# A change to a kernel

A Trainium2 kernel in raw Bass. Each change is traced through the code before it is run; then its result is given, and at the end why.

## The inputs

From the reference program:

~~~python
kernel_name = 'mk_conv_preact_d2_conv_nchw8_r2_1a1ac5'
~~~

The reference program's inputs, by name, type and shape:

~~~text
x: float32 [2, 8, 256, 512]
L0_conv_Wq: float32 [8, 256, 256]
L0_conv_bq: float32 [8, 256]
L0_conv_q_conv_w: float32 [8, 8, 1, 7]
L0_conv_q_conv_b: float32 [8]
L0_conv_Wk: float32 [8, 256, 256]
L0_conv_bk: float32 [8, 256]
L0_conv_k_conv_w: float32 [8, 8, 1, 7]
L0_conv_k_conv_b: float32 [8]
L0_conv_Wv: float32 [8, 256, 256]
L0_conv_bv: float32 [8, 256]
L0_conv_v_conv_w: float32 [8, 8, 1, 7]
L0_conv_v_conv_b: float32 [8]
L0_conv_Wo: float32 [8, 256, 256]
L0_conv_bo: float32 [8, 256]
L0_conv_o_conv_w: float32 [8, 8, 1, 1]
L0_conv_o_conv_b: float32 [8]
L1_conv_weight: float32 [8, 8, 3, 3]
L1_conv_bias: float32 [8]
~~~

## The kernel

This version passes the check below. Parts that the changes do not touch are left out, as marked.

~~~python
import math
from contextlib import ExitStack
import numpy as np
import concourse.bass as bass
from concourse import mybir
FP32 = mybir.dt.float32
BF16 = mybir.dt.bfloat16
ALU = mybir.AluOpType
ACT = mybir.ActivationFunctionType
AX = mybir.AxisListType
B, C, F, W = 2, 8, 256, 512
P = 128
HEADS = 8
DH = F // HEADS
GROUPS = 4
CPG = C // GROUPS
FH = F // P
QKV = 3 * F
TAPS = 7
PAD = TAPS // 2
# ... lines 21 to 27 stand in the diff
OR = KR - 3
BLOCKS = -(-F // OR)
def sphere_taps():
    polar = np.linspace(1.0 / (2 * F), 1.0 - 1.0 / (2 * F), F) * np.pi
    sin_p, cos_p = np.sin(polar), np.cos(polar)
    scale = np.pi / F
    taps = [dict() for _ in range(F)]
    for ky in range(3):
        for kx in range(3):
            dx, dy = (kx - 1) * scale, (ky - 1) * scale
            radial, height = sin_p + cos_p * dy, -cos_p + sin_p * dy
            shift = np.arctan2(dx, radial) / (2 * np.pi) * W
            row = np.arctan2(np.sqrt(radial ** 2 + dx ** 2), -height) / np.pi * F - 0.5
            for h in range(F):
                y0, x0 = int(np.floor(row[h])), int(np.floor(shift[h]))
                wy, wx = row[h] - y0, shift[h] - x0
                for yy, cy in ((y0, 1 - wy), (y0 + 1, wy)):
                    for xx, cx in ((x0, 1 - wx), (x0 + 1, wx)):
                        at = taps[h].setdefault((min(max(yy, 0), F - 1), xx), {})
                        at[(ky, kx)] = at.get((ky, kx), 0.0) + cy * cx
    return taps
def sphere_plan():
    taps = sphere_taps()
    blocks, entries = [], []
    for i in range(BLOCKS):
        h0, n = OR * i, min(OR, F - OR * i)
        used = [(h, at, k) for h in range(h0, h0 + n) for at, k in taps[h].items()]
        r0 = min(min(at[0] for _, at, _ in used), F - KR)
        assert max(at[0] for _, at, _ in used) < r0 + KR
        shifts = sorted({at[1] for _, at, _ in used})
        blocks.append((h0, n, r0, shifts, len(entries)))
        for s in shifts:
            coef = np.zeros((3, 3, KR, OR))
# ... lines 61 to 64 left out
            entries.append(coef)
    e = np.stack(entries, 3)
    side = e[[0, 2]].reshape(2 * 3 * KR, -1)
    centre = e[1].reshape(3 * KR, -1)
    return blocks, np.concatenate([side, np.zeros((P - 6 * KR, side.shape[1]))]).astype(np.float32), \
        np.concatenate([centre, np.zeros((P - 3 * KR, side.shape[1]))]).astype(np.float32)
SPHERE_BLOCKS, SPHERE_SIDE, SPHERE_CENTRE = sphere_plan()
ENTRIES = SPHERE_SIDE.shape[1] // OR
CHUNK = 36
CHUNKS = -(-ENTRIES // CHUNK)
SPHERE_SIDE, SPHERE_CENTRE = (np.pad(a, ((0, 0), (0, (CHUNKS * CHUNK - ENTRIES) * OR))) for a in (SPHERE_SIDE, SPHERE_CENTRE))
def sphere_runs():
    runs = []
    for i, (h0, n, r0, shifts, _) in enumerate(SPHERE_BLOCKS):
        j = runs[-1][0] if runs else None
        if runs and (n, h0 - r0, shifts) == (SPHERE_BLOCKS[j][1], SPHERE_BLOCKS[j][0] - SPHERE_BLOCKS[j][2], SPHERE_BLOCKS[j][3]):
            runs[-1] = (j, runs[-1][1] + 1)
        else:
            runs.append((i, 1))
    return runs
SPHERE_RUNS = sphere_runs()
MAX_SHIFT = max(max(abs(s) for s in blk[3]) for blk in SPHERE_BLOCKS)
PAD_L = max(-min(min(blk[3]) for blk in SPHERE_BLOCKS), 0)
PAD_R = max(max(blk[3]) for blk in SPHERE_BLOCKS)
# ... lines 89 to 100 stand in the diff
    part = np.arange(P)
    same_group = (part[:, None] % C // CPG == part[None, :] % C // CPG) / float(P // C * CPG)
    slot = np.zeros((P, KR), np.float32)
    slot[part, part % KR] = 1.0
    return {
        "ident": np.eye(P, dtype=np.float32),
        "cos": cos, "sin": sin,
        "same_group": same_group.astype(np.float32),
        "slot": slot,
        "side": SPHERE_SIDE, "centre": SPHERE_CENTRE,
    }
def allocators(nc, ctx):
    def sb(name, shape, dt=FP32):
        return ctx.enter_context(nc.sbuf_tensor(name, shape, dt))
    def ps(name, shape):
        return ctx.enter_context(nc.psum_tensor(name, shape, FP32))
    def sem(name):
        return ctx.enter_context(nc.semaphore(name))
    return sb, ps, sem
def used(n):
    return not isinstance(n, int) or n > 0
def primed(engine, sems, n):
    for s in sems:
        engine.sem_inc(s, n)
def project(nc, T, Y):
    with ExitStack() as ctx:
        sb, ps, sem = allocators(nc, ctx)
# ... lines 128 to 142 left out
        zero = sb("p_zero", [2 * PAD * C, QKV])
        w = [sb(f"p_w{s}", [P, FH, QKV]) for s in range(2)]
        wh = [sb(f"p_wh{s}", [P, FH, QKV], BF16) for s in range(2)]
        wl = [sb(f"p_wl{s}", [P, FH, QKV], BF16) for s in range(2)]
        bias = [sb(f"p_bias{s}", [P, 2, QKV // 2]) for s in range(2)]
        WT = W // P
        y = [sb(f"p_y{s}", [P, 2, QKV // 2]) for s in range(WT)]
        acc = [ps(f"p_acc{s}", [P, 2, 512]) for s in range(WT)]
# ... lines 151 to 166 left out
        acc_full = [sem(f"p_acc_full{s}") for s in range(2)]
# ... lines 168 to 172 left out
        def _(sp):
            primed(sp, y_out, 1)
            for k, (b, g) in enumerate(ORDER):
                t0 = (b * C + g * CPG) * FH
                sp.dma_start(x[:, t0:t0 + GT, :],
                             T["x"][b, g * CPG:(g + 1) * CPG].rearrange("c (f p) w -> p (c f) w", p=P)).then_inc(x_in[k], 16)
            sp.wait_ge(zero_set, 1)
            for b in range(B):
                sp.dma_start(Y[b, 0:PAD].rearrange("w c f -> (w c) f"), zero[0:PAD * C]).then_inc(zero_out, 16)
                for r0 in range(PAD + W, YROWS, 2 * PAD):
                    n = min(2 * PAD, YROWS - r0)
                    sp.dma_start(Y[b, r0:r0 + n].rearrange("w c f -> (w c) f"), zero[0:n * C]).then_inc(zero_out, 16)
# ... lines 185 to 195 left out
        def _(act):
            for cc in range(2):
                act.dma_start(w[cc][:], T["w_qkv"][cc].rearrange("(h p) n -> p h n", p=P)).then_inc(w_in[cc], 16)
                act.dma_start(bias[cc][:], T["b_qkv"][cc:cc + 1].rearrange("a (h n) -> a h n", h=2)
                              .broadcast_to([P, 2, QKV // 2])).then_inc(bias_in[cc], 16)
            act.wait_ge(dve, 3)
            nc.scalar.activation(std[:], vare[:], ACT.Sqrt).then_inc(std_ready, 1)
            for k, (b, g) in enumerate(ORDER):
                t0 = (b * C + g * CPG) * FH
                act.wait_ge(normed, k + 1)
                nc.scalar.activation(xh[:, t0:t0 + GT, :], x[:, t0:t0 + GT, :], ACT.Copy).then_inc(x_hi, 1)
            def high_part(i, cc):
                act.wait_ge(w_in[cc], 16 * (i + 1))
                act.wait_ge(acc_full[cc], 1 + i * B * WT)
                nc.scalar.activation(wh[cc][:], w[cc][:], ACT.Copy).then_inc(wh_done, 1)
            for cc in range(2):
                high_part(0, cc)
            with act.Fori(1, C // 2) as i:
                for cc in range(2):
                    act.wait_ge(w_split, 2 * i + cc - 1)
                    act.dma_start(w[cc][:], T["w_qkv"][bass.ds(2 * i + cc, 1)].rearrange("a (h p) n -> p (a h) n", p=P)).then_inc(w_in[cc], 16)
                    act.wait_ge(y_ready[WT - 1], 1 + B * (2 * i + cc - 1))
                    act.dma_start(bias[cc][:], T["b_qkv"][bass.ds(2 * i + cc, 1)].rearrange("a (h n) -> a h n", h=2)
                                  .broadcast_to([P, 2, QKV // 2])).then_inc(bias_in[cc], 16)
                    high_part(i, cc)
        @block.gpsimd
        def _(pool):
            nc.gpsimd.memset(ones[:], 1.0 / P).then_inc(ones_set, 1)
            nc.gpsimd.memset(zero[:], 0.0).then_inc(zero_set, 1)
            with pool.Fori(0, C // 2) as i:
                for cc in range(2):
                    pool.wait_ge(wh_done, 2 * i + cc + 1)
                    nc.gpsimd.tensor_tensor(wl[cc][:], w[cc][:], wh[cc][:], ALU.subtract).then_inc(w_split, 1)
        @block.vector
        def _(v):
# ... lines 231 to 241 left out
            nc.vector.tensor_tensor(dev[:], mv[:, :, 0], acc[WT - 1][:, 0, 0:B * GROUPS], ALU.subtract).then_inc(group_stats, 1)
            v.wait_ge(group_stats, B * GROUPS + 1)
            nc.vector.tensor_tensor(dev2[:], dev[:], dev[:], ALU.mult).then_inc(group_stats, 1)
# ... lines 245 to 247 left out
            nc.vector.tensor_scalar(vare[:], var[:], 1e-5, None, ALU.add).then_inc(dve, 1)
# ... lines 249 to 251 left out
            nc.vector.scalar_tensor_tensor(shift[:], mean[:], -1.0, rstd[:], ALU.mult, ALU.mult).then_inc(dve, 1)
            v.wait_ge(dve, 5)
            for k, (b, g) in enumerate(ORDER):
                t0, kg = (b * C + g * CPG) * FH, b * GROUPS + g
                nc.vector.tensor_scalar(x[:, t0:t0 + GT, :], x[:, t0:t0 + GT, :], rstd[:, kg:kg + 1], shift[:, kg:kg + 1],
                                        ALU.mult, ALU.add).then_inc(normed, 1)
            for k, (b, g) in enumerate(ORDER):
                t0 = (b * C + g * CPG) * FH
                v.wait_ge(x_hi, k + 1)
                nc.vector.tensor_tensor(xl[:, t0:t0 + GT, :], x[:, t0:t0 + GT, :], xh[:, t0:t0 + GT, :], ALU.subtract).then_inc(x_lo, 1)
            with v.Fori(0, C // 2) as i:
                for cc in range(2):
                    v.wait_ge(bias_in[cc], 16 * (i + 1))
                    for b in range(B):
                        for t in range(WT):
                            n = (i * 2 + cc) * B + b
                            v.wait_ge(acc_full[cc], 1 + (i * B + b) * WT + t + 1)
                            v.wait_ge(y_out[t], 1 + 16 * n)
                            nc.vector.tensor_tensor(y[t][:], acc[t][:, :, 0:QKV // 2], bias[cc][:], ALU.add).then_inc(y_ready[t], 1)
        @block.tensor
        def _(pe):
            primed(pe, acc_full, 1)
# ... lines 274 to 279 left out
            with pe.Fori(0, C // 2) as i:
                for cc in range(2):
                    pe.wait_ge(w_split, 2 * i + cc + 1)
                    for b in range(B):
                        pe.wait_ge(x_lo, i * 2 + b + 1)
                        for t in range(WT):
                            n = (i * 2 + cc) * B + b
                            pe.wait_ge(y_ready[t], 1 + n)
                            for half in range(2):
                                cols = slice(half * (QKV // 2), (half + 1) * (QKV // 2))
                                for fh in range(FH):
                                    tile = bass.ds(i * (2 * FH) + (b * C + cc) * FH + fh, 1)
                                    hi = xh[:, tile, t * P:(t + 1) * P].rearrange("p a n -> p (a n)")
                                    lo = xl[:, tile, t * P:(t + 1) * P].rearrange("p a n -> p (a n)")
                                    out = acc[t][:, half, 0:QKV // 2]
                                    nc.tensor.matmul(out, hi, wh[cc][:, fh, cols], start=fh == 0, stop=False)
                                    nc.tensor.matmul(out, hi, wl[cc][:, fh, cols], start=False, stop=False)
                                    last = nc.tensor.matmul(out, lo, wh[cc][:, fh, cols], start=False, stop=fh == FH - 1)
                            last.then_inc(acc_full[cc], 1)
def convolve(nc, T, Y, QK, V):
# ... lines 300 to 325 stand in the diff
        rope_done = sem("c_rope_done")
        hi_done = sem("c_hi_done")
# ... lines 328 to 439 stand in the diff
        QT = W // P
        STEPS = HEADS * QT
        CHANNELS = 2
        UNITS = B * CHANNELS
        ITERATIONS = C // CHANNELS
        DV = DH + 1
        KROWS = 3 * DH
        SHIFTED = KROWS + 2
        PROBS = 2
        PARTS = 4
        ident = sb("a_ident", [P, P])
        ident16 = sb("a_ident16", [P, P], BF16)
        o = [sb(f"a_o{s}", [P, QT, F]) for s in range(2)]
        q = [sb(f"a_q{u}", [SHIFTED, HEADS, W], BF16) for u in range(UNITS)]
        k = [sb(f"a_k{u}", [SHIFTED, HEADS, W], BF16) for u in range(UNITS)]
        v = [sb(f"a_v{s}", [P, QT, F]) for s in range(2)]
        vp = [sb(f"a_vp{s}", [P, QT * HEADS, DV + DH], BF16) for s in range(2)]
        wo = [sb(f"a_wo{s}", [P, FH, F]) for s in range(CHANNELS)]
# ... lines 458 to 467 left out
        row = [ps(f"a_row{s}", [P, W]) for s in range(2)]
        col = [ps(f"a_col{s}", [P, W]) for s in range(2)]
        mix = [ps(f"a_mix{s}", [P, QT, DV]) for s in range(2)]
        turned = ps("a_turned", [2 * HEADS, W])
        out = ps("a_out", [P, W])
# ... lines 473 to 508 left out
        def pipeline(engine, ops):
# ... lines 510 to 513 left out
            with engine.Fori(0, ITERATIONS - 1) as i:
# ... lines 515 to 520 left out
                for f in at[t]:
                    f(ITERATIONS - 1)
        def steps(first, emit, kinds=range(QT)):
            return [(STEPS * u + first + t, lambda i, u=u, t=t: emit(i, u, t // QT, t % QT))
                    for u in range(UNITS) for t in range(STEPS) if t % QT in kinds]
        def heads(first, emit):
            return [(STEPS * u + first + QT * h, lambda i, u=u, h=h: emit(i, u, h)) for u in range(UNITS) for h in range(HEADS)]
        def units(first, emit):
            return [(STEPS * u + first, lambda i, u=u: emit(i, u)) for u in range(UNITS)]
        def tails(first, emit, kinds=range(2 * FH)):
            return [(STEPS * u + first + 2 * j, lambda i, u=u, j=j: emit(i, u, j)) for u in range(UNITS) for j in kinds]
        block = ctx.enter_context(nc.Block())
        @block.sync
        def _(sp):
            sp.dma_start(ident[:], T["ident"]).then_inc(const_in, 16)
            def load(i):
                for u in range(UNITS):
# ... lines 538 to 544 stand in the diff
                    if used(unit - 1):
                        sp.wait_ge(v_lo, unit - 1)
                    sp.dma_start(v[u % 2][:], V[s, bass.ds(c, 1), 0:W].rearrange("a (t p) f -> p (a t) f", p=P)).then_inc(v_in[u % 2], 16)
                    if s == B - 1:
                        if used(unit - UNITS + 1):
                            sp.wait_ge(out_kept, 2 * FH * (unit - UNITS + 1))
                        sp.dma_start(wo[u // B][:], T["w_o"][bass.ds(c, 1)].rearrange("a (h p) f -> p (a h) f", p=P)).then_inc(wo_in[u // B], 16)
                        sp.dma_start(bo[u // B][:], T["b_o"][bass.ds(c, 1)].rearrange("a p h -> p (a h)")).then_inc(wo_in[u // B], 16)
            load(0)
            with sp.Fori(1, ITERATIONS) as i:
                load(i)
        @block.tensor
        def _(pe):
            pe.wait_ge(const_in, 16)
            pe.wait_ge(ident16_set, 1)
            pe.wait_ge(ones_set, UNITS)
            def row_scores(i, u, h, qt):
# ... lines 562 to 568 left out
            def turn_max(i, u):
# ... lines 570 to 573 left out
                for qt in range(QT):
                    last = nc.tensor.matmul(turned[:, qt * P:(qt + 1) * P], maxparts[u][:, :, qt], ident16[:], start=True, stop=True)
# ... lines 576 to 584 left out
            def mix_step(i, u, h, qt):
# ... lines 586 to 594 left out
                for kt in range(QT):
                    vpart = vp[u % 2][:, kt * HEADS + h, :]
                    nc.tensor.matmul(mix[h % 2][:, qt, :], ph[h % PARTS][:, kt, at], vpart[:, 0:DV], start=kt == 0, stop=False)
                    nc.tensor.matmul(mix[h % 2][:, qt, 0:DH], ph[h % PARTS][:, kt, at], vpart[:, DV:], start=False, stop=False)
# ... lines 599 to 621 left out
        def _(ve):
# ... lines 623 to 626 left out
            for s in range(2):
                nc.vector.memset(vp[s][:, :, DH:DV], 1.0).then_inc(ones_set, 1)
# ... lines 629 to 632 left out
            def split_max(i, u):
                unit = UNITS * i + u
                high, low = (maxparts[u][:, n * HEADS:(n + 1) * HEADS, :].rearrange("p h t -> p (h t)") for n in range(2))
                ve.wait_ge(max_done, STEPS * (unit + 1))
                nc.vector.tensor_copy(high, negmax[u][:]).then_inc(max_hi, 1)
                ve.wait_ge(max_hi, unit + 1)
                nc.vector.tensor_tensor(low, negmax[u][:], high, ALU.subtract).then_inc(max_split, 1)
# ... lines 640 to 643 left out
            def low_part(i, u, h, kt):
                head = HEADS * (UNITS * i + u) + h
                ve.wait_ge(hi_act, HI_ACT * head + kt + 1)
                nc.vector.tensor_tensor(pl[h % PARTS][:, kt, :], prob[h % PROBS][:, kt, :], ph[h % PARTS][:, kt, :],
                                        ALU.subtract).then_inc(lo_dve, 1)
            def invert(i, u, h):
                ve.wait_ge(mixed, QT * (HEADS * (UNITS * i + u) + h + 1))
                nc.vector.reciprocal(inverse[h % 2][:].unsqueeze(2), mix[h % 2][:, :, DH:DV]).then_inc(inverted, 1)
            def norm(i, u, h):
# ... lines 653 to 656 left out
                nc.vector.tensor_tensor(o[u % 2][:, :, h * DH:(h + 1) * DH], mix[h % 2][:, :, 0:DH],
                                        inverse[h % 2][:].unsqueeze(2).broadcast_to([P, QT, DH]), ALU.mult).then_inc(normed, 1)
# ... lines 659 to 661 left out
        def _(act):
            act.wait_ge(ones_set, UNITS + 2)
            def v_high(i, u):
# ... lines 665 to 668 left out
                nc.scalar.activation(vp[u % 2][:, :, 0:DH], v[u % 2][:].rearrange("p t (h d) -> p (t h) d", d=DH), ACT.Copy).then_inc(v_hi, 1)
            def keep_max(i, u):
                unit = UNITS * i + u
                act.wait_ge(max_turned, unit + 1)
                nc.scalar.activation(maxrows[u][:], turned[:], ACT.Copy).then_inc(max_kept, 1)
# ... lines 674 to 686 left out
            def high_part(i, u, h, kt):
                head = HEADS * (UNITS * i + u) + h
                act.wait_ge(exp_done, QT * head + kt + 1)
                nc.scalar.activation(ph[h % PARTS][:, kt, :], prob[h % PROBS][:, kt, :], ACT.Copy).then_inc(hi_act, 1)
            def keep_out(i, u, j):
                unit = UNITS * i + u
                act.wait_ge(out_full, 2 * FH * unit + j + 1)
                if j < FH:
                    nc.scalar.activation(oT[:, j, :], out[:], ACT.Copy).then_inc(out_kept, 1)
                else:
                    if used(unit):
                        act.wait_ge(z_stored[j - FH], 16 * unit)
                    nc.scalar.activation(z[j - FH][:], out[:], ACT.Identity, bias=bo[u // B][:, j - FH:j - FH + 1]).then_inc(out_kept, 1)
# ... lines 700 to 710 left out
        def _(pool):
            def v_low(i, u):
                pool.wait_ge(v_hi, UNITS * i + u + 1)
                nc.gpsimd.tensor_tensor(vp[u % 2][:, :, DV:], v[u % 2][:].rearrange("p t (h d) -> p (t h) d", d=DH),
                                        vp[u % 2][:, :, 0:DH], ALU.subtract).then_inc(v_lo, 1)
            def low_part(i, u, h, kt):
# ... lines 717 to 721 left out
                nc.gpsimd.tensor_tensor(pl[h % PARTS][:, kt, :], prob[h % PROBS][:, kt, :], ph[h % PARTS][:, kt, :],
                                        ALU.subtract).then_inc(lo_pool, 1)
            pipeline(pool, units(EXP - 1, v_low) + steps(EXP + 2, low_part, kinds=(1, 2, 3)))
def residual(nc, T, Z, X1, S):
    with ExitStack() as ctx:
        sb, ps, sem = allocators(nc, ctx)
        NB = F // KR
        U = 4
# ... lines 730 to 741 left out
        consts_in = sem("r_consts_in")
# ... lines 743 to 745 left out
        acc_full = sem("r_acc_full")
# ... lines 747 to 757 left out
        def before(b, i, s):
            return b * NB + i * U + s
        @block.sync
        def _(sp):
            sp.wait_ge(wzero, 1)
            for r in range(KR):
                sp.dma_start(wmix[r * C:(r + 1) * C, r * C:(r + 1) * C], T["w_mix"]).then_inc(consts_in, 16)
                sp.dma_start(bmix[r * C:(r + 1) * C], T["b_mix"]).then_inc(consts_in, 16)
            sp.dma_start(group[:], T["same_group"]).then_inc(consts_in, 16)
            for b in range(B):
                with sp.Fori(0, NB // U) as i:
                    for s in range(U):
                        rows = bass.ds((i * U + s) * KR, KR)
                        sp.wait_ge(acc_full, U + before(b, i, s) - U + 1)
                        sp.dma_start(z[s][:], Z[b, rows].rearrange("h c w -> (h c) w")).then_inc(z_in[s], 16)
                        sp.wait_ge(x1_ready, U + before(b, i, s) - U + 1)
                        sp.dma_start(x[s][:],
                                     T["x"][b, :, rows].rearrange("c h w -> h c w")).then_inc(x_in[s], 16)
# ... lines 776 to 779 left out
        def _(pe):
            primed(pe, [acc_full], U)
            pe.wait_ge(consts_in, 16 * NCONST)
            for b in range(B):
                with pe.Fori(0, NB // U) as i:
                    for s in range(U):
                        pe.wait_ge(z_in[s], 16 * (b * (NB // U) + i + 1))
                        pe.wait_ge(x1_ready, U + before(b, i, s) - U + 1)
                        nc.tensor.matmul(acc[s][:], wmix[:], z[s][:], start=True, stop=True).then_inc(acc_full, 1)
# ... lines 789 to 794 left out
        def _(v):
            primed(v, [x1_ready], U)
            v.wait_ge(consts_in, 16 * NCONST)
            for b in range(B):
                with v.Fori(0, NB // U) as i:
                    for s in range(U):
                        turn = b * (NB // U) + i
                        v.wait_ge(acc_full, U + before(b, i, s) + 1)
                        v.wait_ge(x_in[s], 16 * (turn + 1))
                        v.wait_ge(x1_stored[s], U + 16 * STORES * turn)
                        nc.vector.scalar_tensor_tensor(x1[s][:], acc[s][:], bmix[:], x[s][:], ALU.add, ALU.add).then_inc(x1_ready, 1)
                        v.wait_ge(x1_ready, U + before(b, i, s) + 1)
                        nc.vector.bn_stats(stats[:, b, bass.ds(i * U + s, 1), :].rearrange("p a n -> p (a n)"), x1[s][:]).then_inc(stats_done, 1)
# ... lines 808 to 812 left out
            nc.vector.tensor_tensor(small[:, 1, :], mv[:, :, 0], sums[:, 0, :], ALU.subtract).then_inc(dve, 1)
            v.wait_ge(dve, 2)
            nc.vector.tensor_tensor(small[:, 2, :], small[:, 1, :], small[:, 1, :], ALU.mult).then_inc(dve, 1)
            v.wait_ge(summed, 2)
            nc.vector.tensor_scalar(small[:, 4, :], sums[:, 1, :], 1e-5, None, ALU.add).then_inc(dve, 1)
# ... lines 818 to 820 left out
            nc.vector.scalar_tensor_tensor(out[:, :, 1], small[:, 0, :], -1.0, out[:, :, 0], ALU.mult, ALU.mult).then_inc(dve, 1)
        @block.scalar
        def _(act):
            primed(act, x1_stored, U)
            for b in range(B):
                with act.Fori(0, NB // U) as i:
                    for s in range(U):
                        rows = bass.ds((i * U + s) * KR, KR)
                        act.wait_ge(x1_ready, U + before(b, i, s) + 1)
# ... lines 830 to 839 left out
def sphere(nc, T, X1, S, out):
    with ExitStack() as ctx:
        sb, ps, sem = allocators(nc, ctx)
        M = OR * C
# ... lines 844 to 852 left out
        bias = sb("s_bias", [M, 1])
# ... lines 854 to 862 left out
        consts_in = sem("s_consts_in")
# ... lines 864 to 872 left out
        acc_full = [sem(f"s_acc_full{s}") for s in range(B)]
# ... lines 874 to 892 left out
        def _(sp):
            sp.dma_start(side[:], T["side"]).then_inc(consts_in, 16)
            sp.dma_start(centre[:], T["centre"]).then_inc(consts_in, 16)
            sp.dma_start(slot[:], T["slot"]).then_inc(consts_in, 16)
            for kx in range(3):
                for ky in range(3):
                    to = w_centre if kx == 1 else w_side
                    p0 = (ky if kx == 1 else kx // 2 * 3 + ky) * KR
                    sp.dma_start(to[p0:p0 + KR], T["w_sphere"][kx, ky:ky + 1].broadcast_to([KR, C, C])).then_inc(consts_in, 16)
            for r in range(OR):
                sp.dma_start(bias[r * C:(r + 1) * C], T["b_sphere"]).then_inc(consts_in, 16)
            sp.dma_start(norm[:], S).then_inc(consts_in, 16)
# ... lines 905 to 923 left out
        def _(act):
            act.wait_ge(consts_in, 16 * NCONST)
            with act.Fori(0, CHUNKS) as i:
                for o in range(C):
                    act.wait_ge(made_full, i * C + o + 1)
                    nc.scalar.activation(mat_h[:, bass.ds(i * CHUNK, CHUNK), o::C].rearrange("p e h -> p (e h)"),
                                         made[o % 4][:], ACT.Copy).then_inc(mat_hi, 1)
            for at, h0, n, r0, shifts, e0 in blocks(act):
                c0, cols = span(shifts)
                for b in range(B):
                    act.wait_ge(raw_in[b], 16 * (at + 1))
                    act.wait_ge(xl_done[b], at)
                    nc.scalar.activation(xn[b][:, 0:cols], raw[b][:, 0:cols], ACT.Identity, bias=norm[:, b, 1:2],
                                         scale=norm[:, b, 0:1]).then_inc(xn_done[b], 1)
                    act.wait_ge(xn_done[b], at + 1)
                    act.wait_ge(acc_full[b], at)
                    nc.scalar.activation(xh[b][:, 0:cols], xn[b][:, 0:cols], ACT.Copy).then_inc(xh_done[b], 1)
        @block.vector
        def _(v):
            primed(v, [mat_lo], MADE)
            v.wait_ge(consts_in, 16 * NCONST)
            for o in range(C):
                for k, w_, l_ in ((KS, w_side, l_side), (KC, w_centre, l_centre)):
                    nc.vector.tensor_tensor(l_[0:k, o, :].rearrange("p (s c) -> p s c", c=C),
                                            w_[0:k, o, :].unsqueeze(1).broadcast_to([k, KR, C]),
                                            slot[0:k].unsqueeze(2).broadcast_to([k, KR, C]), ALU.mult).then_inc(l_ready, 1)
            with v.Fori(0, CHUNKS) as i:
                for o in range(C):
                    v.wait_ge(mat_hi, i * C + o + 1)
                    at = bass.ds(i * CHUNK, CHUNK)
                    nc.vector.tensor_tensor(mat_l[:, at, o::C].rearrange("p e h -> p (e h)"), made[o % 4][:],
                                            mat_h[:, at, o::C].rearrange("p e h -> p (e h)"), ALU.subtract).then_inc(mat_lo, 1)
            for at, h0, n, r0, shifts, e0 in blocks(v):
                c0, cols = span(shifts)
                for b in range(B):
                    v.wait_ge(xh_done[b], at + 1)
                    nc.vector.tensor_tensor(xl[b][:, 0:cols], xn[b][:, 0:cols], xh[b][:, 0:cols], ALU.subtract).then_inc(xl_done[b], 1)
                for b in range(B):
                    v.wait_ge(acc_full[b], at + 1)
                    v.wait_ge(res_in[b], 16 * (at + 1))
                    v.wait_ge(y_stored[b], 16 * at)
                    nc.vector.scalar_tensor_tensor(y[b][0:n * C], acc[b][0:n * C, :], bias[0:n * C], res[b][0:n * C],
                                                   ALU.add, ALU.add).then_inc(y_ready[b], 1)
        @block.tensor
        def _(pe):
            pe.wait_ge(l_ready, 2 * C)
            with pe.Fori(0, CHUNKS) as i:
                for o in range(C):
                    pe.wait_ge(mat_lo, MADE + i * C + o - MADE + 1)
                    cols = bass.ds(i * (CHUNK * OR), CHUNK * OR)
                    nc.tensor.matmul(made[o % 4][:], l_side[0:KS, o, :], side[0:KS, cols], start=True, stop=False)
                    nc.tensor.matmul(made[o % 4][:], l_centre[0:KC, o, :], centre[0:KC, cols],
                                     start=False, stop=True).then_inc(made_full, 1)
            pe.wait_ge(mat_lo, MADE + CHUNKS * C)
            for at, h0, n, r0, shifts, e0 in blocks(pe):
                for b in range(B):
                    pe.wait_ge(xl_done[b], at + 1)
                    pe.wait_ge(y_ready[b], at)
                    for j, s in enumerate(shifts):
                        c0 = s - min(shifts)
                        hi = mat_h[:, bass.ds(e0 + j, 1), :].rearrange("p a m -> p (a m)")
                        lo = mat_l[:, bass.ds(e0 + j, 1), :].rearrange("p a m -> p (a m)")
                        nc.tensor.matmul(acc[b][0:M, :], hi, xh[b][:, c0:c0 + W], start=j == 0, stop=False)
                        nc.tensor.matmul(acc[b][0:M, :], hi, xl[b][:, c0:c0 + W], start=False, stop=False)
                        last = nc.tensor.matmul(acc[b][0:M, :], lo, xh[b][:, c0:c0 + W], start=False, stop=j == len(shifts) - 1)
                    last.then_inc(acc_full[b], 1)
def program(nc, T, out):
# ... lines 991 to 997 stand in the diff
    S = dram("S", (P, B, 2))
    project(nc, T, Y)
    convolve(nc, T, Y, QK, V)
    attend(nc, T, QK, V, Z)
    residual(nc, T, Z, X1, S)
    sphere(nc, T, X1, S, out)
def kernel(**inputs):
    import concourse.bacc as bacc
    from concourse.bass_utils import run_bass_kernel_spmd as run
    a = {name: np.asarray(v) for name, v in inputs.items()}
    layer = lambda name: a["L0_conv_" + name]
    taps = np.stack([layer(n + "_conv_w")[:, :, 0, :] for n in "qkv"])
    taps = np.ascontiguousarray(taps.transpose(2, 0, 1, 3)[..., ::-1]).reshape(C, 3 * C, TAPS)
    arrays = {
        "x": a["x"],
        "w_qkv": np.concatenate([layer("W" + n).transpose(0, 2, 1) for n in "qkv"], 2),
        "b_qkv": np.concatenate([layer("b" + n) for n in "qkv"], 1),
        "taps": np.pad(taps, ((0, 0), (0, 0), (KW - TAPS, OW - 1))),
        "qkv_conv_b": np.stack([layer(n + "_conv_b") for n in "qkv"]),
        "w_o": layer("Wo").transpose(0, 2, 1),
        "b_o": layer("bo").reshape(C, FH, P).transpose(0, 2, 1),
        "w_mix": layer("o_conv_w")[:, :, 0, 0].T,
        "b_mix": layer("o_conv_b").reshape(C, 1),
        "w_sphere": a["L1_conv_weight"].transpose(3, 2, 0, 1),
        "b_sphere": a["L1_conv_bias"].reshape(C, 1),
# ... lines 1023 to 1025 left out
    T, ins = {}, {}
    for name, v in arrays.items():
        v = np.ascontiguousarray(v)
        ins["in_" + name] = v
        T[name] = nc.dram_tensor("in_" + name, v.shape, mybir.dt.from_np(v.dtype), kind="ExternalInput").ap()
    out = nc.dram_tensor("out", a["x"].shape, mybir.dt.from_np(a["x"].dtype), kind="ExternalOutput").ap()
    program(nc, T, out)
    return run(nc, [ins], core_ids=[0]).results[0]["out"]
~~~

## The check

Each version is built for the chip and then run in the instruction-level simulator with its race detector on. The run must end, and the outputs must be finite and agree with the reference within bounds. A version can fail by a data race, a semaphore race, a deadlock, NaN or inf, wrong values, a read of memory that it has not written, or a refusal by the build. The simulator fills memory that was never written with NaN and refuses most reads of bytes that still belong to an earlier tile. The race detector takes semaphore waits and drains, with what follows from them, as order. Queue order serves between TensorE's matmuls and transposes, except in the row-tile case below; on another engine it does not order a compute instruction's write after an earlier compute instruction's read, whatever the distance. It also counts as data races, when nothing orders them, two engines on one PSUM bank and 32-partition quadrant, reads included; two matmuls from different row tiles of one tiling mode into one bank and quadrant; and two Pool instructions in which different Q7 cores both read or both write the same 16 partitions, the cores being counted from each operand's start partition. A wait on an engine's compute instruction covers its earlier compute instructions. Most reads of SBUF or PSUM bytes last written under another tensor's name are refused, padding included.

## Change 1, to the kernel above

~~~diff
--- before.py
+++ after.py
@@ -21,7 +21,6 @@
 KW = P // C
 OW = KW - TAPS + 1
 WINDOWS = -(-W // OW)
-WIN_UNROLL = 4
 WPAD = WINDOWS * OW
 YROWS = WPAD + 2 * PAD
 KR = P // C
@@ -89,12 +88,15 @@
 XROW = PAD_L + W + PAD_R
 def rope_tables():
     inv = (np.float32(1.0) / np.float32(10000.0) ** (np.arange(0, DH, 2, dtype=np.float32) / np.float32(DH))).astype(np.float32)
-    angle = (np.arange(W, dtype=np.float32)[:, None] * inv[None, :]).astype(np.float32)
+    angle = (np.arange(WPAD, dtype=np.float32)[:, None] * inv[None, :]).astype(np.float32)
     cos = np.repeat(np.cos(angle.astype(np.float64)), 2, -1).T
     sin = np.repeat(np.sin(angle.astype(np.float64)), 2, -1).T
     sin = sin * np.where(np.arange(DH) % 2 == 0, -1.0, 1.0)[:, None]
     scale = 1.0 / math.sqrt(F)
-    out = [np.tile(np.stack([t * scale, t], 1), (P // DH, 1, 1)).astype(np.float32) for t in (cos, sin)]
+    out = []
+    for t in (cos, sin):
+        t = np.tile(np.stack([t * scale, t], 1), (P // DH, 1, 1)).reshape(P, 2, 1, 2, WPAD // 2)
+        out.append(np.repeat(t, FH, 2).transpose(0, 3, 1, 2, 4).reshape(P, 2, -1).astype(np.float32))
     return out
 def constants():
     cos, sin = rope_tables()
@@ -300,26 +302,36 @@
     with ExitStack() as ctx:
         sb, ps, sem = allocators(nc, ctx)
         KF = 2 * FH
+        SLOTS = 4
+        RW = WINDOWS // 4
+        BR = WINDOWS // RW
+        ROUNDS = B * BR
+        CW = 2 * RW * OW
+        OI = C // 4
+        LEAD = 2
+        gate = sb("c_gate", [1, 2])
         band = sb("c_band", [P, 3, C * OW])
-        qk = sb("c_qk", [P, KF, C, WPAD])
-        qk_bias = sb("c_qk_bias", [P, 2, FH, C])
+        qk = sb("c_qk", [P, 2, C, KF, CW])
+        qk_bias = sb("c_qk_bias", [P, KF, C])
         v_bias = sb("c_v_bias", [C * OW, 1])
-        cos = sb("c_cos", [P, 2, W])
-        sin = sb("c_sin", [P, 2, W])
-        win = [sb(f"c_win{s}", [P, QKV]) for s in range(WIN_UNROLL)]
-        vout = [sb(f"c_v{s}", [C * OW, F]) for s in range(WIN_UNROLL)]
-        turned = [sb(f"c_turned{s}", [P, KF, W]) for s in range(2)]
-        hi = [sb(f"c_hi{s}", [P, KF, W], BF16) for s in range(2)]
-        lo = [sb(f"c_lo{s}", [P, KF, W], BF16) for s in range(2)]
-        acc_qk = [ps(f"c_acc_qk{s}", [P, 512]) for s in range(WIN_UNROLL)]
-        acc_v = [ps(f"c_acc_v{s}", [P, 512]) for s in range(WIN_UNROLL)]
-        band_zero = sem("c_band_zero")
+        cos = sb("c_cos", [P, 2, KF * CW])
+        sin = sb("c_sin", [P, 2, KF * CW])
+        win = [sb(f"c_win{s}", [P, QKV]) for s in range(SLOTS)]
+        vout = [sb(f"c_v{s}", [C * OW, F]) for s in range(SLOTS)]
+        straight = [sb(f"c_straight{s}", [P, OI, KF, CW]) for s in range(2)]
+        turned = [sb(f"c_turned{s}", [P, OI, KF, CW]) for s in range(2)]
+        hi = [sb(f"c_hi{s}", [P, OI, KF, CW], BF16) for s in range(2)]
+        lo = [sb(f"c_lo{s}", [P, OI, KF, CW], BF16) for s in range(2)]
+        acc_qk = [ps(f"c_acc_qk{s}", [P, 512]) for s in range(SLOTS)]
+        acc_v = [ps(f"c_acc_v{s}", [P, 512]) for s in range(SLOTS)]
         consts_in = sem("c_consts_in")
-        win_in = [sem(f"c_win_in{s}") for s in range(WIN_UNROLL)]
-        acc_full = [sem(f"c_acc_full{s}") for s in range(WIN_UNROLL)]
-        qk_read = [sem(f"c_qk_read{s}") for s in range(WIN_UNROLL)]
-        v_read = [sem(f"c_v_read{s}") for s in range(WIN_UNROLL)]
-        v_stored = [sem(f"c_v_stored{s}") for s in range(WIN_UNROLL)]
+        win_in = [sem(f"c_win_in{s}") for s in range(SLOTS)]
+        acc_full = sem("c_acc_full")
+        qk_read = sem("c_qk_read")
+        v_read = sem("c_v_read")
+        v_stored = [sem(f"c_v_stored{s}") for s in range(SLOTS)]
+        item_taken = sem("c_item_taken")
+        gated = sem("c_gated")
         turn_done = sem("c_turn_done")
         sin_done = sem("c_sin_done")
         cos_done = sem("c_cos_done")
@@ -328,112 +340,179 @@
         lo_done = sem("c_lo_done")
         hi_stored = [sem(f"c_hi_stored{s}") for s in range(2)]
         lo_stored = [sem(f"c_lo_stored{s}") for s in range(2)]
-        TURNS = WINDOWS // WIN_UNROLL
         NCONST = KW + 2 * FH + 1 + 2
         block = ctx.enter_context(nc.Block())
+        def freed(r, j):
+            before = j - SLOTS if j >= SLOTS else (RW - 1 - j) // SLOTS * SLOTS + j - RW
+            return SLOTS + r * RW + before + 1
+        def uses(r, j):
+            return r * len(range(j % SLOTS, RW, SLOTS)) + j // SLOTS
+        def item(r, x):
+            return 2 * (r - LEAD) + x
+        def flat(tile):
+            return tile[:].rearrange("p o k w -> p o (k w)")
         @block.sync
         def _(sp):
             for w in range(KW):
                 sp.dma_start(band[w * C:(w + 1) * C].rearrange("c k (o w) -> c (k o) w", w=OW),
                              T["taps"][:, :, KW - 1 - w:KW - 1 - w + OW]).then_inc(consts_in, 16)
-            for kind in range(2):
-                for fh in range(FH):
-                    sp.dma_start(qk_bias[:, kind, fh, :],
-                                 T["qkv_conv_b"][kind:kind + 1].broadcast_to([P, C])).then_inc(consts_in, 16)
+            for kf in range(KF):
+                sp.dma_start(qk_bias[:, kf, :],
+                             T["qkv_conv_b"][kf // FH:kf // FH + 1].broadcast_to([P, C])).then_inc(consts_in, 16)
             sp.dma_start(v_bias[:],
                          T["qkv_conv_b"][2].rearrange("(o w a) -> o w a", w=1, a=1).broadcast_to([C, OW, 1])).then_inc(consts_in, 16)
             sp.dma_start(cos[:], T["cos"]).then_inc(consts_in, 16)
             sp.dma_start(sin[:], T["sin"]).then_inc(consts_in, 16)
             for b in range(B):
-                with sp.Fori(0, WINDOWS // WIN_UNROLL) as i:
-                    for s in range(WIN_UNROLL):
-                        sp.wait_ge(acc_full[s], 1 + b * TURNS + i)
-                        sp.dma_start(win[s][:], Y[b, bass.ds((i * WIN_UNROLL + s) * OW, KW)].rearrange("w c f -> (w c) f")
-                                     ).then_inc(win_in[s], 16)
+                with sp.Fori(0, BR) as i:
+                    for j in range(RW):
+                        sp.wait_ge(acc_full, freed(b * BR + i, j))
+                        sp.dma_start(win[j % SLOTS][:], Y[b, bass.ds((i * RW + j) * OW, KW)].rearrange("w c f -> (w c) f")
+                                     ).then_inc(win_in[j % SLOTS], 16)
         @block.tensor
         def _(pe):
-            primed(pe, acc_full, 1)
+            primed(pe, [acc_full], SLOTS)
             pe.wait_ge(consts_in, 16 * NCONST)
-            for b in range(B):
-                with pe.Fori(0, WINDOWS // WIN_UNROLL) as i:
-                    for s in range(WIN_UNROLL):
-                        pe.wait_ge(win_in[s], 16 * (b * TURNS + i + 1))
-                        pe.wait_ge(qk_read[s], 1 + b * TURNS + i)
-                        pe.wait_ge(v_read[s], 1 + b * TURNS + i)
-                        for kf in range(KF):
-                            nc.tensor.matmul(acc_qk[s][:, kf * C * OW:(kf + 1) * C * OW], win[s][:, kf * P:(kf + 1) * P],
-                                             band[:, kf // FH, :], start=True, stop=True)
-                        nc.tensor.matmul(acc_v[s][0:C * OW, 0:F], band[:, 2, :], win[s][:, 2 * F:3 * F],
-                                         start=True, stop=True).then_inc(acc_full[s], 1)
+            with pe.Fori(0, ROUNDS) as r:
+                for j in range(RW):
+                    s = j % SLOTS
+                    pe.wait_ge(win_in[s], 16 * (uses(r, j) + 1))
+                    pe.wait_ge(qk_read, freed(r, j))
+                    pe.wait_ge(v_read, freed(r, j))
+                    for kf in range(KF):
+                        nc.tensor.matmul(acc_qk[s][:, kf * C * OW:(kf + 1) * C * OW], win[s][:, kf * P:(kf + 1) * P],
+                                         band[:, kf // FH, :], start=True, stop=True)
+                    nc.tensor.matmul(acc_v[s][0:C * OW, 0:F], band[:, 2, :], win[s][:, 2 * F:3 * F],
+                                     start=True, stop=True).then_inc(acc_full, 1)
         @block.vector
         def _(v):
-            primed(v, qk_read, 1)
+            primed(v, [qk_read, rope_done, lo_done], SLOTS)
+            nc.vector.memset(gate[:], 0.0).then_inc(gated, 1)
+            v.wait_ge(gated, 1)
             v.wait_ge(consts_in, 16 * NCONST)
-            for b in range(B):
-                if b:
-                    v.wait_ge(lo_done, b * C)
-                with v.Fori(0, WINDOWS // WIN_UNROLL) as i:
-                    for s in range(WIN_UNROLL):
-                        v.wait_ge(acc_full[s], 1 + b * TURNS + i + 1)
-                        w0 = (i * WIN_UNROLL + s) * OW
-                        nc.vector.tensor_tensor(
-                            qk[:, :, :, bass.ds(w0, OW)].rearrange("p a o w -> p (a o) w"),
-                            acc_qk[s][:, 0:KF * C * OW].rearrange("p (a w) -> p a w", w=OW),
-                            qk_bias[:].rearrange("p k f (o w) -> p (k f o) w", w=1).broadcast_to([P, KF * C, OW]),
-                            ALU.add).then_inc(qk_read[s], 1)
-                for s in range(WIN_UNROLL):
-                    v.wait_ge(qk_read[s], 1 + (b + 1) * TURNS)
-                for o in range(C):
-                    n = b * C + o
-                    if n >= 2:
-                        v.wait_ge(rope_done, n - 1)
-                    nc.vector.stream_shuffle(turned[n % 2][:], qk[:, :, o, 0:W], [d ^ 1 for d in range(32)]).then_inc(turn_done, 1)
-                    v.wait_ge(sin_done, n + 1)
-                    v.wait_ge(cos_done, n + 1)
-                    nc.vector.tensor_tensor(qk[:, :, o, 0:W], qk[:, :, o, 0:W], turned[n % 2][:], ALU.add).then_inc(rope_done, 1)
-                    v.wait_ge(hi_done, n + 1)
-                    if n >= 2:
-                        v.wait_ge(lo_stored[n % 2], 16 * (n // 2))
-                    nc.vector.tensor_tensor(lo[n % 2][:], qk[:, :, o, 0:W], hi[n % 2][:], ALU.subtract).then_inc(lo_done, 1)
+            def windows(r, js):
+                for j in js:
+                    v.wait_ge(acc_full, SLOTS + r * RW + j + 1)
+                    nc.vector.tensor_tensor(
+                        qk[:, bass.ds((r >> 1) & 1, 1), :, :, bass.ds((r & 1) * (RW * OW) + j * OW, OW)].rearrange("p a o k w -> p k (a o) w"),
+                        acc_qk[j % SLOTS][:, 0:KF * C * OW].rearrange("p (k o w) -> p k o w", k=KF, w=OW),
+                        qk_bias[:].unsqueeze(3).broadcast_to([P, KF, C, OW]), ALU.add).then_inc(qk_read, 1)
+            def turn(r, x):
+                v.wait_ge(item_taken, item(r, x) + 1)
+                v.wait_ge(rope_done, SLOTS + item(r, x) - 1)
+                nc.vector.tensor_copy(gate[:, 1:2], gate[:, 0:1]).then_inc(gated, 1)
+                nc.vector.stream_shuffle(flat(turned[x]), flat(straight[x]), [d ^ 1 for d in range(32)]).then_inc(turn_done, 1)
+            def add(r, x):
+                v.wait_ge(sin_done, item(r, x) + 1)
+                v.wait_ge(cos_done, item(r, x) + 1)
+                nc.vector.tensor_tensor(flat(straight[x]), flat(straight[x]), flat(turned[x]), ALU.add).then_inc(rope_done, 1)
+            def low(r, x):
+                v.wait_ge(hi_done, item(r, x) + 1)
+                v.wait_ge(lo_stored[x], SLOTS + 16 * OI * (r - LEAD))
+                nc.vector.tensor_tensor(flat(lo[x]), flat(straight[x]), flat(hi[x]), ALU.subtract).then_inc(lo_done, 1)
+            def full_round(r, first=False, convolving=True):
+                turn(r, 0)
+                if not first:
+                    add(r - 1, 1)
+                if convolving:
+                    if not first:
+                        v.wait_ge(item_taken, item(r, 0))
+                    windows(r, range(0, 4))
+                if not first:
+                    low(r - 1, 1)
+                if convolving:
+                    windows(r, range(4, 8))
+                turn(r, 1)
+                add(r, 0)
+                if convolving:
+                    windows(r, range(8, 11))
+                low(r, 0)
+                if convolving:
+                    windows(r, range(11, RW))
+            with v.Fori(0, LEAD) as r:
+                windows(r, range(RW))
+            full_round(LEAD, first=True)
+            with v.Fori(LEAD + 1, ROUNDS) as r:
+                full_round(r)
+            with v.Fori(ROUNDS, ROUNDS + LEAD) as r:
+                full_round(r, convolving=False)
+            add(ROUNDS + LEAD - 1, 1)
+            low(ROUNDS + LEAD - 1, 1)
         @block.gpsimd
         def _(pool):
-            for b in range(B):
-                for o in range(C):
-                    n = b * C + o
-                    tab = [t[:].rearrange("p k (a w) -> p k a w", a=1).broadcast_to([P, 2, FH, W]) for t in (cos, sin)]
-                    pool.wait_ge(turn_done, n + 1)
-                    mine = qk[:, :, o, 0:W].rearrange("p (k f) w -> p k f w", k=2)
-                    nc.gpsimd.tensor_tensor(mine, mine, tab[0], ALU.mult).then_inc(cos_done, 1)
-                    other = turned[n % 2][:].rearrange("p (k f) w -> p k f w", k=2)
-                    nc.gpsimd.tensor_tensor(other, other, tab[1], ALU.mult).then_inc(sin_done, 1)
+            for first in range(LEAD, ROUNDS + LEAD, 2):
+                tables = [t[:, (first - LEAD) // 2 % 2:(first - LEAD) // 2 % 2 + 1].broadcast_to([P, OI, KF * CW]) for t in (cos, sin)]
+                with pool.Fori(first, first + 2) as r:
+                    for x in range(2):
+                        pool.wait_ge(turn_done, item(r, x) + 1)
+                        nc.gpsimd.tensor_tensor(flat(straight[x]), flat(straight[x]), tables[0], ALU.mult).then_inc(cos_done, 1)
+                        nc.gpsimd.tensor_tensor(flat(turned[x]), flat(turned[x]), tables[1], ALU.mult).then_inc(sin_done, 1)
         @block.scalar
         def _(act):
-            primed(act, v_read + v_stored, 1)
+            primed(act, [v_read] + v_stored + hi_stored + lo_stored, SLOTS)
             act.wait_ge(consts_in, 16 * NCONST)
-            for b in range(B):
-                with act.Fori(0, WINDOWS // WIN_UNROLL) as i:
-                    for s in range(WIN_UNROLL):
-                        act.wait_ge(acc_full[s], 1 + b * TURNS + i + 1)
-                        act.wait_ge(v_stored[s], 1 + 16 * (b * TURNS + i))
-                        nc.scalar.activation(vout[s][:], acc_v[s][0:C * OW, 0:F], ACT.Identity, bias=v_bias[:]).then_inc(v_read[s], 1)
-                        act.wait_ge(v_read[s], 1 + b * TURNS + i + 1)
-                        act.dma_start(V[b, :, bass.ds((i * WIN_UNROLL + s) * OW, OW), :], vout[s][:]).then_inc(v_stored[s], 16)
-                for o in range(C):
-                    n = b * C + o
-                    act.wait_ge(rope_done, n + 1)
-                    if n >= 2:
-                        act.wait_ge(hi_stored[n % 2], 16 * (n // 2))
-                        act.wait_ge(lo_done, n - 1)
-                    nc.scalar.activation(hi[n % 2][:], qk[:, :, o, 0:W], ACT.Copy).then_inc(hi_done, 1)
-                    act.wait_ge(hi_done, n + 1)
-                    act.dma_start(QK[b, o, 0].rearrange("k (f p) w -> p (k f) w", p=P), hi[n % 2][:]).then_inc(hi_stored[n % 2], 16)
-                    act.wait_ge(lo_done, n + 1)
-                    act.dma_start(QK[b, o, 1].rearrange("k (f p) w -> p (k f) w", p=P), lo[n % 2][:]).then_inc(lo_stored[n % 2], 16)
-            for s in range(WIN_UNROLL):
-                act.wait_ge(v_stored[s], 1 + 16 * B * TURNS)
+            def windows(r, js):
+                for j in js:
+                    s = j % SLOTS
+                    act.wait_ge(acc_full, SLOTS + r * RW + j + 1)
+                    act.wait_ge(v_stored[s], SLOTS + 16 * uses(r, j))
+                    nc.scalar.activation(vout[s][:], acc_v[s][0:C * OW, 0:F], ACT.Identity, bias=v_bias[:]).then_inc(v_read, 1)
+                    act.wait_ge(v_read, SLOTS + r * RW + j + 1)
+                    act.dma_start(V[bass.ds((r >> 2) & 1, 1), :, bass.ds((r & 3) * (RW * OW) + j * OW, OW), :].rearrange("a o w f -> (a o) w f"),
+                                  vout[s][:]).then_inc(v_stored[s], 16)
+            def take(r, x, done):
+                act.wait_ge(qk_read, SLOTS + done)
+                act.wait_ge(lo_done, SLOTS + item(r, x) - 1)
+                nc.scalar.activation(straight[x][:].rearrange("p o k w -> p (o k w)"),
+                                     qk[:, bass.ds((r >> 1) & 1, 1), bass.ds((r & 1) * (2 * OI) + x * OI, OI)].rearrange("p a o k w -> p (a o k w)"),
+                                     ACT.Copy).then_inc(item_taken, 1)
+            def store(r, x, part, parts, stored):
+                b, half, o = ((r - LEAD) >> 2) & 1, ((r - LEAD) >> 1) & 1, (r & 1) * (2 * OI) + x * OI
+                for m in range(OI):
+                    act.dma_start(QK[bass.ds(b, 1), bass.ds(o + m, 1), part, :, :, bass.ds(half * CW, CW)].rearrange("a o k (f p) w -> p (a o k f) w", p=P),
+                                  parts[x][:, m]).then_inc(stored[x], 16)
+            def high(r, x):
+                act.wait_ge(rope_done, SLOTS + item(r, x) + 1)
+                act.wait_ge(hi_stored[x], SLOTS + 16 * OI * (r - LEAD))
+                nc.scalar.activation(flat(hi[x]), flat(straight[x]), ACT.Copy).then_inc(hi_done, 1)
+                act.wait_ge(hi_done, item(r, x) + 1)
+                store(r, x, 0, hi, hi_stored)
+            def store_low(r, x):
+                act.wait_ge(lo_done, SLOTS + item(r, x) + 1)
+                store(r, x, 1, lo, lo_stored)
+            def full_round(r, done, first=False, convolving=True):
+                if not first:
+                    high(r - 1, 1)
+                if convolving:
+                    windows(r, range(0, 4))
+                take(r, 1, done)
+                if not first:
+                    store_low(r - 1, 1)
+                if convolving:
+                    windows(r, range(4, 8))
+                high(r, 0)
+                if convolving:
+                    windows(r, range(8, RW))
+                store_low(r, 0)
+            with act.Fori(0, LEAD) as r:
+                windows(r, range(RW))
+            take(LEAD, 0, LEAD * RW)
+            full_round(LEAD, LEAD * RW, first=True)
+            take(LEAD + 1, 0, (LEAD + 1) * RW)
+            with act.Fori(LEAD + 1, ROUNDS) as r:
+                full_round(r, r * RW)
+                take(r + 1, 0, r * RW + RW)
+            with act.Fori(ROUNDS, ROUNDS + LEAD - 1) as r:
+                full_round(r, ROUNDS * RW, convolving=False)
+                take(r + 1, 0, ROUNDS * RW)
+            full_round(ROUNDS + LEAD - 1, ROUNDS * RW, convolving=False)
+            high(ROUNDS + LEAD - 1, 1)
+            store_low(ROUNDS + LEAD - 1, 1)
+            for s in range(SLOTS):
+                act.wait_ge(v_stored[s], SLOTS + 16 * uses(ROUNDS, s))
             for s in range(2):
-                act.wait_ge(hi_stored[s], 16 * B * C // 2)
-                act.wait_ge(lo_stored[s], 16 * B * C // 2)
+                act.wait_ge(hi_stored[s], SLOTS + 16 * OI * ROUNDS)
+                act.wait_ge(lo_stored[s], SLOTS + 16 * OI * ROUNDS)
 def attend(nc, T, QK, V, Z):
     with ExitStack() as ctx:
         sb, ps, sem = allocators(nc, ctx)
@@ -538,7 +617,7 @@
                     s, c, unit = u % B, CHANNELS * i + u // B, UNITS * i + u
                     if used(unit - UNITS + 1):
                         sp.wait_ge(col_full, STEPS * (unit - UNITS + 1))
-                    src = QK[s, bass.ds(c, 1)].rearrange("a p k (h d) w -> p k (a d) h w", d=DH)
+                    src = QK[s, bass.ds(c, 1), :, :, :, 0:W].rearrange("a p k (h d) w -> p k (a d) h w", d=DH)
                     for r, (qpart, kpart) in enumerate(((0, 0), (0, 1), (1, 0))):
                         sp.dma_start(q[u][r * DH:(r + 1) * DH], src[qpart, 0]).then_inc(qk_in[u], 16)
                         sp.dma_start(k[u][r * DH:(r + 1) * DH], src[kpart, 1]).then_inc(qk_in[u], 16)
@@ -991,7 +1070,7 @@
     def dram(name, shape, dt=FP32):
         return nc.dram_tensor(name, shape, dt).ap()
     Y = dram("Y", (B, YROWS, C, QKV))
-    QK = dram("QK", (B, C, 2, 2, F, W), BF16)
+    QK = dram("QK", (B, C, 2, 2, F, WPAD), BF16)
     V = dram("V", (B, C, WPAD, F))
     Z = dram("Z", (B, F, C, W))
     X1 = dram("X1", (B, F, C, XROW))
~~~

### Trace

1. Hunks in diff order.
 - Header: `WIN_UNROLL` goes.
 - `rope_tables`: length WPAD, reshaped to (P, 2, FH-repeated row).
 - `convolve` allocations: `qk` becomes `[P, 2, C, KF, CW]`; `straight` and `gate` are new; `turned`, `hi`, `lo`, `cos`, `sin` are resized; per-slot semaphores merge into `acc_full`, `qk_read`, `v_read`; `item_taken` and `gated` are new.
 - Engine bodies: sync, tensor, vector, gpsimd and scalar are rewritten as rounds.
 - `attend` load: source sliced `0:W`.
 - `program`: QK in DRAM widens to WPAD.

2. Constants. KW = 128/8 = 16, OW = 16-7+1 = 10, WINDOWS = ceil(512/10) = 52, WPAD = 520, YROWS = 526. FH = 2, KF = 4, SLOTS = 4, RW = 13, BR = 4, ROUNDS = 8, CW = 260, OI = 2, LEAD = 2. Rounds 0-3 are batch 0, rounds 4-7 batch 1, and two rounds fill one 260-column half.

3. Space. `qk` is 2·8·4·260·4 = 66560 bytes per partition, the same as before (4·8·520·4). `cos` and `sin` are 8320 each, `straight` and `turned` 16640 per pair, `hi` and `lo` 8320 per pair; `win`, `vout` and `band` add 12288 + 4096 + 960. The total is near 151 kB, well under 208 KiB. `acc_qk` and `acc_v` are eight 2 KiB tiles, exactly eight banks. Space closes.

4. Tables. `t` goes to (128, 2, 1, 2, 260), is repeated to (128, 2, 2, 2, 260), and `transpose(0, 3, 1, 2, 4)` gives half, kind, fh, w, that is (128, 2, 1040). This matches `cos` `[P, 2, KF * CW]`, and Pool picks the half with `(first - LEAD) // 2 % 2` = 0, 1, 0, 1 for first = 2, 4, 6, 8. Correct.

5. Do the merged counters still protect the slots? `freed(r, j)` for j = 4: 4+13r+0+1, the completion of window j=0. For j = 0: (12)//4*4+0-13 = -1, the previous round's j=12, same slot 0. For j = 1: 8+1-13 = -4, which is j=9; j = 2 gives j=10; j = 3 gives j=11. At r = 0, j = 0 the value is 4, met by `primed(pe, [acc_full], SLOTS)`. `uses(r, j)` counts 4 per round for slot 0 and 3 for the others, so `16 * (uses(r, j) + 1)` is exact. Each `win_in[s]` has one DMA in flight. PE waits on both `qk_read` and `v_read` before overwriting a bank, so no engine meets PE there.

6. The matmul groups: four outputs of 80 columns in one bank, each `start=True, stop=True`. The Trainium skill's PSUM page says a starting matmul clears bits over the bank but not data; nothing accumulates across these, so the data survive.

7. Store counters. `hi_stored[x]` gains 32 per round. `SLOTS + 16 * OI * (r - LEAD)` is everything issued so far, which also satisfies the DMA page's warning about two DMAs sharing a semaphore. At the end 4+16·2·8 = 260, matching eight rounds from 2 to 9. `v_stored` at the end uses `uses(8, s)`, again all of them.

8. Does anything stall in rounds 0 and 1? DVE runs `windows(r, range(RW))` twice and ACT does the same for V, each freeing slots. After 26 windows, `qk_read` is 30. No wait there depends on `item_taken`. Startup runs through.

9. Who writes what ACT's `take` reads? The DVE write is `qk[:, bass.ds((r >> 1) & 1, 1), :, :, bass.ds((r & 1) * (RW * OW) + j * OW, OW)]`. By hand: r = 0 goes to half 0, columns 0-129; r = 1 to half 0, columns 130-259; r = 2 and 3 to half 1; r = 4 and 5 to half 0; r = 6 and 7 to half 1.

10. The read is `qk[:, bass.ds((r >> 1) & 1, 1), bass.ds((r & 1) * (2 * OI) + x * OI, OI)]`, in `take(r, x, done)`. The first call is `take(LEAD, 0, LEAD * RW)`: r = 2, x = 0. The index is (2 >> 1) & 1 = 1, channels 0-1, all four kf, all 260 columns. Work for round r belongs to the data of round r-2: `item` is `2 * (r - LEAD) + x`, and `store` uses `((r - LEAD) >> 1) & 1` = 0 for its half. Half 0 is what rounds 0 and 1 filled, yet `take` names half 1.

11. Could half 1 have been written before this read? `act.wait_ge(qk_read, SLOTS + done)` waits for 4+26 = 30, met after rounds 0 and 1. DVE's first write to half 1 is in `full_round(LEAD, first=True)`, behind `turn(r, 0)`, whose first line is `v.wait_ge(item_taken, item(r, x) + 1)`, that is `item_taken >= 1`. That increment comes only from this same `take(2, 0)`. So on every schedule the first copy reads half 1 before any write to it under the name `c_qk`. No memset of `qk` is in the printed diff, and the whole `convolve` body stands in it apart from a couple of semaphore lines. The bytes are either never written or left by `project`'s tensors.

12. Later rounds show the same swap. `take(2, 1, 26)` waits for the same 30 while DVE may be doing `windows(2, range(0, 4))` into half 1, columns 0-39, over all channels; only `turn(2, 1)` waits for `item_taken >= 2`. That is an unordered pair between ACT and DVE, but it comes after the first read. At r = 4 the read index is 0, the half being refilled for batch 1.

13. Remaining places. `straight[x]` is reused behind `lo_done >= SLOTS + item - 1`, the item two earlier, which was the last reader on DVE; `high` on ACT precedes it through `hi_done`. `turned[x]` is reused behind `rope_done >= SLOTS + item - 1`. `gate` is memset and waited for before its first copy. The `attend` slice `0:W` drops the eight padded columns. These hold.

14. Weighing. The copy in `take(2, 0)` is certain on every schedule: it reads half 1 of `qk` with nothing written there, and DVE is held behind it. The race in step 12 is real but later, and wrong or non-finite values would only follow. The forecast is a refused read of unwritten or foreign bytes at the first `take`.

Verdict before the run: it reads memory that it has not written, or goes out of bounds (chance of passing: 3 in 100).

### Result

The version read memory that it had not written, or went out of bounds.

~~~text
RuntimeError: Attempt to read data for sbuf tensor c_qk (id: 35) accessed memory that's potentially conflicting with
  - p_x (line 116, 
~~~

## Trying a fix

Steps 10 and 11 found it: the refused `c_qk` (id 35) read is likely `take(2, 0)`, on half 1; those bytes still count as `p_x`, where the message is cut. The read index needs `r - LEAD`, as `store` has; the DVE write index is right.

~~~diff
--- before.py
+++ after.py
@@ -465,5 +465,5 @@
                 act.wait_ge(lo_done, SLOTS + item(r, x) - 1)
                 nc.scalar.activation(straight[x][:].rearrange("p o k w -> p (o k w)"),
-                                     qk[:, bass.ds((r >> 1) & 1, 1), bass.ds((r & 1) * (2 * OI) + x * OI, OI)].rearrange("p a o k w -> p (a o k w)"),
+                                     qk[:, bass.ds(((r - LEAD) >> 1) & 1, 1), bass.ds((r & 1) * (2 * OI) + x * OI, OI)].rearrange("p a o k w -> p (a o k w)"),
                                      ACT.Copy).then_inc(item_taken, 1)
             def store(r, x, part, parts, stored):
~~~

Rounds 2 and 3 now read half 0, filled by rounds 0 and 1 and covered by `qk_read >= 30`; DVE meanwhile fills half 1. Refilling half 0 at r = 4 follows `item_taken >= 5`, after its four readers, so step 12's race goes too. Counts and space stay as they were. The remaining risk is a later fault that the early stop hid, such as a race in the rope stages; the traced waits make that unlikely. Chance of passing: 90 in 100.

The patched version passed the check.

The pass confirms that copying the lagged half closes the refused read, and no later fault showed; the patched version was not run on a chip. It cures the fault: one index changes, while every wait, the two-half overlap and the lag of `LEAD` rounds stay. Nothing is given up. The printed code shows no second place to mend, as `store` already subtracts `LEAD`. The race of step 12 was never run alone.

## Why change 1 failed

A semaphore count says how much has been produced, not where: the half index must name the same data as the count. That most reads of SBUF or PSUM bytes last written under another tensor's name are refused is the check's rule. Before the change `qk` had no halves, and DVE shuffled it only after `v.wait_ge(qk_read[s], 1 + (b + 1) * TURNS)`.

A chip would be harmed, by the code: nothing there refuses the read, so whatever bytes lie there, `project`'s among them, would be rotated and stored as Q and K of channels 0 and 1 for half 0 of batch 0. Not run.

The trace in hindsight. Steps 9 to 11 decided it: the half written, the half read, and the `item_taken` wait that keeps DVE behind the copy.

Step 11 left open whether the bytes were unwritten or from `project`; the message settles that for the bytes it names.

Step 12's second fault, `take(2, 1, 26)` against DVE's writes into half 1, was not reported by the failing run. The patched version lacks it: round 2 reads half 0 while DVE fills half 1, and the refill of half 0 in round 4 comes after `turn(4, 0)`, whose wait for `item_taken` of 5 covers all four items of rounds 2 and 3.

To carry over. When a change makes a consumer lag its producer by some rounds over a two-half buffer, evaluate both half indices at the consumer's first round, and check that every consumer-side half index, including the read's, names the half that the lagged round filled.
